# A change to a kernel

A Trainium2 kernel in raw Bass. Each change is traced through the code before it is run; then its result is given, and at the end why.

## The inputs

The reference program's inputs, by name, type and shape:

~~~text
x: float32 [6250, 64]
src: int32 [206250]
dst: int32 [206250]
edge_attr_48: float32 [206250, 48]
edge_type_3: int32 [206250]
L0_gnn_u: float32 [1, 16]
L0_gnn_W1: float32 [112, 256]
L0_gnn_b1: float32 [256]
L0_gnn_W2: float32 [256, 64]
L0_gnn_b2: float32 [64]
L1_gnn_W: float32 [128, 64]
L1_gnn_b: float32 [64]
L2_gnn_W_att: float32 [64, 512]
L2_gnn_att_src: float32 [8, 64]
L2_gnn_att_dst: float32 [8, 64]
L2_gnn_bias_att: float32 [64]
L2_gnn_W1: float32 [64, 128]
L2_gnn_b1: float32 [128]
L2_gnn_W2: float32 [128, 64]
L2_gnn_b2: float32 [64]
L2_gnn_ln1_g: float32 [64]
L2_gnn_ln1_b: float32 [64]
L2_gnn_ln2_g: float32 [64]
L2_gnn_ln2_b: float32 [64]
L3_gnn_W_rel: float32 [3, 64, 64]
L3_gnn_W_self: float32 [64, 64]
L3_gnn_b_self: float32 [64]
~~~

## The kernel

This version passes the check below. Parts that the changes do not touch are left out, as marked.

~~~python
import concourse.bass as bass
from concourse import mybir
from contextlib import ExitStack
f32, i32, bf16 = mybir.dt.float32, mybir.dt.int32, mybir.dt.bfloat16
ALU = mybir.AluOpType
ACT = mybir.ActivationFunctionType
X = mybir.AxisListType.X
P = 128
D = 64
FE = 48
HEADS = 8
HD = HEADS * D
# ... lines 13 to 27 left out
BN = 4
HOTS = 4
GP = 12
# ... lines 31 to 40 left out
    def __init__(self, nc, ctx, name, loops=0):
        self.nc, self.ctx, self.name = nc, ctx, name
# ... lines 43 to 52 left out
    def add(self, engine, fn, kind="c", n=1, join=False):
        self.steps.append((engine, fn, kind, n, join))
    def beside(self, engine, fn, dma=0, lane=0, join=False):
# ... lines 56 to 62 left out
        before = "c"
# ... lines 64 to 102 left out
        for _ in zip(*(c.emit(engine, eng, 0) for c in chains)):
# ... lines 104 to 106 left out
def build(nc, x, src, dst, edge_attr, edge_type, w0a, b0a, w0b, b0b, w1, b1, watt, att_s, att_d, batt, wf1, bf1, wf2,
# ... lines 108 to 113 left out
    HI = NP // P
# ... lines 115 to 130 left out
    HB = HI * BN
    HP = P // 2
# ... lines 133 to 159 left out
    with top:
        def sb(name, shape, dt=f32, ctx=top):
            return ctx.enter_context(nc.sbuf_tensor(name, shape, dt))
# ... lines 163 to 170 left out
        banks = top.enter_context(nc.psum_tensor("banks", [P, 8, 512], f32))
        ps = [banks[:, b, :] for b in range(8)]
# ... lines 173 to 190 left out
        def bc(ap, shape):
            return ap.to_broadcast(shape)
# ... lines 193 to 241 left out
        def tiles(bank, n, w=D):
# ... lines 243 to 324 left out
        def same_a(e, i):
            e.tensor_tensor(same[:, 1:T], dst_i[:, 1:T], dst_i[:, 0:T - 1], ALU.is_equal)
            e.tensor_tensor(same[:, 0:1], dst_i[:, 0:1], prev_d[:, :], ALU.is_equal)
# ... lines 328 to 334 left out
        ch.add(V, lambda e, i: e.tensor_tensor(prevf[:, :], edge_f[:, 1:2], edge_f[:, 2:3], ALU.is_equal))
# ... lines 336 to 349 left out
        both = sb("both", [P, J, D + FE], f32, nd)
        part = sb("part", [P, J, D], f32, nd)
        cum = sb("cum", [P, P], f32, nd)
        before = sb("before", [P, 1], f32, nd)
# ... lines 354 to 449 left out
        def quad_hots(e, i):
            e.tensor_tensor(hot_hi[0:HI, 0, :, :], bc(ps[7][0:HI, 0:KW4].unsqueeze(1), [HI, NC4, KW4]),
                            bc(thru4_f[0:HI, 0, :].unsqueeze(2), [HI, NC4, KW4]), ALU.is_equal)
            return e.tensor_tensor(hot_lo[0:HI, :, :], bc(ps[7][0:HI, 0:P].unsqueeze(1), [HI, NC4, P]),
                                   bc(thru4_f[0:HI, 1, :].unsqueeze(2), [HI, NC4, P]), ALU.is_equal)
# ... lines 455 to 497 left out
        with ExitStack() as ctx:
# ... lines 499 to 551 left out
            with nc.Block() as block:
# ... lines 553 to 649 left out
                def _(e):
# ... lines 651 to 679 left out
                    for a in range(ZA):
                        e.scalar_tensor_tensor(dig_v[:, :, :, a], dig_a, float(a), dig_p, ALU.is_equal, ALU.mult)
# ... lines 682 to 695 left out
                    def spread(hh, h, m):
# ... lines 697 to 701 left out
                        e.tensor_tensor(place0[b], bc(ps[7][:, 0:P].unsqueeze(1), [P, ZA, P]),
                                        bc(dig[h][:, m, 0:ZA].unsqueeze(2), [P, ZA, P]), ALU.is_equal)
                        for n, t in enumerate((pack[h][:, HS + m, :], left0[0][:, m, :], left0[1][:, m, :])):
                            last = e.scalar_tensor_tensor(spread0[b][n], bc(ps[7][:, 0:ZB].unsqueeze(2), [P, ZB, W0]),
                                                          dig[h][:, m, ZA:ZA + 1], bc(t.unsqueeze(1), [P, ZB, W0]),
                                                          ALU.is_equal, ALU.mult)
                        last.then_inc(s_spread, 1)
                    with e.Fori(0, LOOPS) as i:
                        for h in range(2):
# ... lines 711 to 713 left out
                            for k, (lo, hi) in enumerate(GROUPS):
# ... lines 715 to 718 left out
                                for r in range(lo, hi):
                                    e.scalar_tensor_tensor(scr[4 * m + r - lo][:, :], ps[5][:, (r - lo) * P:(r - lo + 1) * P],
                                                           sfs[h][:, r:r + 1], lower[:, :], ALU.is_equal, ALU.mult,
                                                           accum_out=dups[h][:, r:r + 1])
                                e.tensor_tensor(eq[m][:, 0:n, :], ps[5][:, 0:n * P].rearrange("p (r j) -> p r j", j=P),
                                                bc(sfs[h][:, lo:hi].unsqueeze(2), [P, n, P]), ALU.is_equal)\
# ... lines 725 to 730 left out
                            e.tensor_scalar(dups[h][:, :], dups[h][:, :], 0.0, None, ALU.is_equal).then_inc(s_dup, 1)
# ... lines 732 to 746 left out
                def _(e):
# ... lines 748 to 758 left out
                    def negated(hh):
                        e.wait_ge(s_hot, hh * NG + 1)
                        for n, t in enumerate((dlo, dhi)):
                            last = e.activation(away[n][:, :], t[:, bass.ds(hh * HALF, HALF)], ACT.Copy, scale=-1.0)
                        last.then_inc(s_away, 1)
                    def hots(hh, h, k):
# ... lines 765 to 769 left out
                        for n, w in enumerate((P, HI)):
                            for r in range(a, b):
                                last = e.activation(gap[n][:, r - a, :], iota[:, 0:w], ACT.Square, bias=away[n][:, r:r + 1])
                        last.then_inc(s_gap, 1)
                        e.wait_ge(s_gap, hh * NG + k + 1)
                        e.activation(ohlo[h][:, a:b, :], gap[0][:, 0:b - a, :], ACT.Relu, bias=one[:, 0:1], scale=-1.0)
                        e.activation(ohhi[h][:, a:b, :], gap[1][:, 0:b - a, :], ACT.Relu, bias=one[:, 0:1], scale=-1.0)\
# ... lines 777 to 843 left out
        with ExitStack() as ctx:
# ... lines 845 to 871 left out
            with nc.Block() as block:
# ... lines 873 to 894 left out
                def _(e):
# ... lines 896 to 903 left out
                    def scale(s_r, s_v, n, c, to, s_to):
# ... lines 905 to 946 left out
                    for t in range(NCH + 2):
# ... lines 948 to 956 left out
                        if t < NCH:
                            scale(s_rx, s_vx, 0, t, both[:, span(t), 0:D], s_b)
                        if t >= 2:
                            scale(s_ry, s_vy, 1, t - 2, hs[:, span(t - 2), :], s_h)
                @block.scalar
                def _(e):
# ... lines 963 to 967 left out
                    def root(s_v, n, c, s_to):
                        e.wait_ge(s_v, 2 * c + 2)
                        e.activation(var[:, n, span(c)], var[:, n, span(c)], ACT.Sqrt, bias=eps[:, 0:1], scale=1.0 / D)\
# ... lines 971 to 977 left out
                    def relu(c):
                        for k, (a, b) in enumerate(PARTS):
# ... lines 980 to 982 left out
                            for n in range(2):
                                last = e.activation(hid[:, n, a * P:b * P], ps[2 + 2 * k + n][:, 0:(b - a) * P], ACT.Relu,
                                                    bias=b0a_s[:, n:n + 1])
# ... lines 986 to 1089 left out
                            e.wait_ge(s_back, hh + 1)
                            e.tensor_tensor_scan(sums[:, :, :].rearrange("p f r -> p (f r)"),
                                                 keep[:, :, :].rearrange("p f r -> p (f r)"),
                                                 turned[:, :, :].rearrange("p f r -> p (f r)"), 0.0, ALU.mult, ALU.add)\
                             .then_inc(s_scan, 1)
                @block.sync
                def _(e):
                    for h in range(2):
                        e.dma_start(per_edge(run_d)[:, h:h + 1, :], hs[:, 0:1, :]).then_inc(s_st[h], 16)
                    for h in range(2):
                        e.wait_ge(s_st[h], 16)
                    with e.Fori(0, LP) as i:
                        for h in range(2):
                            hh = i * 2 + h
                            e.wait_ge(s_back, hh + 2)
                            e.dma_start(per_edge(run_d)[:, bass.ds(hh * HALF, HALF), :], run[h][:, :, :])\
                             .then_inc(s_st[h], 16)
                    for h in range(2):
                        e.wait_ge(s_st[h], 16 * (LP + 1))
        def collect(ch, res, table, tail, w, stores=()):
            per = 512 // w
            def carry(e, i):
                for j in range(J):
                    last = e.matmul(ps[j // per][:, (j % per) * w:(j % per + 1) * w], link[:, j, :], tail,
                                    start=True, stop=True)
                return last
            ch.beside("tensor", carry)
            ch.add("gpsimd", lambda e, i: [
                e.indirect_dma_start(res[:, j, :], None, table,
                                     bass.IndirectOffsetOnAxis(ap=last_i[:, j:j + 1], axis=0)) for j in range(J)],
                   "sw", J, join=stores)
            ch.add("vector", lambda e, i: e.tensor_tensor(res[:, :, :], res[:, :, :],
                                                          bc(nonempty[:, :].unsqueeze(2), [P, J, w]), ALU.mult))
            def fold(e, i):
                for b in range(-(-J // per)):
                    n = min(per, J - b * per)
                    last = e.tensor_tensor(res[:, b * per:b * per + n, :], res[:, b * per:b * per + n, :],
                                           ps[b][:, 0:n * w].rearrange("p (j f) -> p j f", f=w), ALU.add)
                return last
            ch.add("vector", fold, join=True)
        with ExitStack() as ctx:
            NT = 2 * KW4
            HT = HP - GP
            NQD = HT // 4
            MM = 2 * HI
            CHUNK = [m * MM // (NQD - 1) for m in range(NQD)]
            table = [sb(f"counts{k}", [P, HT, HB], bf16, ctx) for k in range(2)]
            parts4 = sb("h1_parts", [P, HI, 4 * D], bf16, ctx)
            keep = sb("keep_row", [P, KP4], f32, ctx)
            h1c = table[1][:, :, :].rearrange("p k c -> p (k c)").bitcast(f32)[:, 0:HI * D].rearrange("p (h f) -> p h f", f=D)
            h1r = keep[:, 0:HI * D].rearrange("p (h f) -> p h f", f=D)
            grow = [sb(f"gathered_rows{k}", [P, GP, D], f32, ctx) for k in range(2)]
            node_t = [sb(f"gathered_node{k}", [P, GP], f32, ctx) for k in range(2)]
            gidx = [sb(f"gathered_index{k}", [P, GP], i32, ctx) for k in range(2)]
            gnode = [sb(f"gathered_onehot{k}", [P, GP, BN], f32, ctx) for k in range(2)]
            hlo = [sb(f"hot_src_lo{k}", [P, 4, P], bf16, ctx) for k in range(HOTS + 1)]
            hcd = [sb(f"hot_code{k}", [P, 4, HB], bf16, ctx) for k in range(HOTS + 1)]
            cols = sb("columns_bf16", [P, HB], bf16, ctx)
            colf = sb("columns", [P, HB], f32, ctx)
            code = [sb(f"codes{k}", [P, 2, HT], f32, ctx) for k in range(2)]
            w_i = sb("window_digits_i", [P, 2, P], i32, ctx)
            w_f = sb("window_digits", [P, 4, P], f32, ctx)
            w_node = w_f[:, 3, :]
            w_out = sb("window_outside", [P, P], f32, ctx)
            sums = [sb(f"quad_running{k}", [P, BN, HP], f32, ctx) for k in range(2)]
            fold = sb("fold_parts", [P, D], f32, ctx)
            outs = [t[:, 0:BN, :].rearrange("p d f -> p (d f)") for t in run]
            gapc = [sb(f"code_distance{n}", [P, 4, w], bf16, ctx) for n, w in enumerate((P, HB))]
            negc = [sb(f"codes_negated{k}", [P, 2, 4], f32, ctx) for k in range(2)]
            unit = sb("one_for_codes", [P, 1], f32, ctx)
            s_gapc, s_ahot = (sem(f"quad_{n}", retired4) for n in ("code_distances", "onehots_on_act"))
            (s_ld, s_cols, s_split, s_unp, s_wt, s_code, s_hot, s_built, s_evac, s_prod, s_scan, s_post, s_postc, s_zero) = (
                sem(f"quad_{n}", retired4) for n in (
                    "loads", "columns", "parts", "unpacked", "window_t", "codes", "onehots", "built", "evacuated",
                    "product", "scanned", "post", "post_copied", "zeroed"))
            s_st4 = [sem(f"quad_stored{k}", retired4) for k in range(2)]
            s_grow = [[sem(f"quad_rows_gathered{k}_{n}", retired4) for n in range(2)] for k in range(2)]
            s_gidx, s_gnode, s_gsum, s_gpace = (sem(f"quad_{n}", retired4) for n in ("gather_index", "gather_onehot", "gather_summed", "gather_pace"))
            def slot(q):
                return q % HOTS if q < NQD - 1 else HOTS
            assert NQD == 3 * HOTS + 1
            def real(i, s, lag):
                return not isinstance(i, int) or 0 <= 2 * i + s - lag < NT
            def sweep(turn):
                def go(e):
                    for s in range(2):
                        turn(e, 0, s)
                    with e.Fori(0, KW4 - 1) as i:
                        for s in range(2):
                            turn(e, i + 1, s)
                    for s in range(2):
                        turn(e, KW4, s)
                return go
            with nc.Block() as block:
                @block.sync
                def _(e):
                    h1v = h1_d.rearrange("(h l) f -> l h f", l=P)
                    for a, b in ((0, HI // 2), (HI // 2, HI)):
                        e.dma_start(h1c[:, a:b, :], h1v[:, a:b, :]).then_inc(s_ld, 16)
                    e.wait_ge(s_split, 5)
                    e.dma_start(keep[:, :], keep_d.partition_broadcast(P)).then_inc(s_ld, 16)
                    for k in range(2):
                        e.sem_inc(s_st4[k], 16)
                    def turn(e, i, s):
                        if real(i, s, 2):
                            e.wait_ge(s_postc, 2 * i + s)
                            e.dma_start(quad_d[bass.ds((2 * i + s - 2) * HP, HP), :], outs[s][0:HP, :])\
                             .then_inc(s_st4[s], 16)
                    sweep(turn)(e)
                    for k in range(2):
                        e.wait_ge(s_st4[k], 16 * (KW4 + 1))
                @block.gpsimd
                def _(e):
                    e.iota(colf[:, :], [[1, HB]], base=0, channel_multiplier=0, allow_small_or_imprecise_dtypes=True)\
                     .then_inc(s_cols, 1)
                    def gather(i, s):
                        h = 2 * i + s
                        e.wait_ge(s_gidx, h + 1)
                        e.wait_ge(s_gsum, h + 1)
                        e.sem_inc(s_gpace, 1)
                        for u in range(GP):
                            if u > 1:
                                e.wait_ge(s_grow[s][u % 2], i * 8 * GP + 16 * (u // 2))
                                e.sem_inc(s_gpace, 1)
                            e.indirect_dma_start(grow[s][:, u, :], None, h1_d,
                                                 bass.IndirectOffsetOnAxis(ap=gidx[s][:, u:u + 1], axis=0))\
                             .then_inc(s_grow[s][u % 2], 16)
                    with e.Fori(0, KW4) as i:
                        for s in range(2):
                            gather(i, s)
                @block.vector
                def _(e):
                    e.memset(sums[1][:, :, HP - 1], 0.0).then_inc(s_scan, 1)
                    for k in range(2):
                        e.memset(ps[4 + k][D:P, BN * HT:BN * HP], 0.0).then_inc(s_zero, 1)
                    e.tensor_copy(fold[0:D, :], ident[0:D, 0:D]).then_inc(s_zero, 1)
                    e.tensor_copy(fold[D:P, :], ident[D:P, D:P]).then_inc(s_zero, 1)
                    e.memset(parts4[:, :, 3 * D:4 * D], 0.0).then_inc(s_zero, 1)
                    e.memset(unit[:, :], 1.0)
                    e.wait_ge(s_cols, 1)
                    e.tensor_copy(cols[:, :], colf[:, :]).then_inc(s_cols, 1)
                    def unpack(w):
                        k = slice(w * P, (w + 1) * P) if isinstance(w, int) else bass.ds(w * P, P)
                        b = slice(w, w + 1) if isinstance(w, int) else bass.ds(w, 1)
                        e.wait_ge(s_wt, w + 1)
                        e.tensor_scalar(w_node[:, :], dst_w4[:, k], base4[:, b], None, ALU.subtract).then_inc(s_unp, 1)
                        e.tensor_scalar(w_i[:, 0, :], src_w4[:, k], P - 1, None, ALU.bitwise_and).then_inc(s_unp, 1)
                        e.tensor_scalar(w_i[:, 1, :], src_w4[:, k], 7, None, ALU.logical_shift_right).then_inc(s_unp, 1)
                        e.wait_ge(s_unp, w * 6 + 3)
                        e.tensor_scalar(w_out[:, :], w_node[:, :], float(BN) - 0.5, 512.0, ALU.is_gt, ALU.mult)\
                         .then_inc(s_unp, 1)
                        e.tensor_copy(w_f[:, 0, :], w_i[:, 0, :])
                        e.tensor_copy(w_f[:, 2, :], src_w4[:, k])
                        e.scalar_tensor_tensor(w_f[:, 1, :], w_i[:, 1, :], float(BN), w_node[:, :], ALU.mult, ALU.add)\
                         .then_inc(s_unp, 1)
                        e.wait_ge(s_unp, w * 6 + 5)
                        e.tensor_tensor(w_f[:, 1, :], w_f[:, 1, :], w_out[:, :], ALU.add).then_inc(s_unp, 1)
                    def split():
                        e.wait_ge(s_ld, 32)
                        for n in range(3):
                            left = h1r if n else h1c
                            if n:
                                e.wait_ge(s_split, 2 * n)
                            e.tensor_copy(parts4[:, :, n * D:(n + 1) * D], left[:, :, :]).then_inc(s_split, 1)
                            if n < 2:
                                e.wait_ge(s_split, 2 * n + 1)
                                e.tensor_tensor(h1r[:, :, :], left[:, :, :], parts4[:, :, n * D:(n + 1) * D], ALU.subtract)\
                                 .then_inc(s_split, 1)
                    def hots(i, s, q):
                        g = (2 * i + s) * NQD + q
                        e.wait_ge(s_built, g + 1)
                        for u in range(4):
                            n = 4 * q + u
                            e.tensor_scalar(hlo[slot(q)][:, u, :], cols[:, 0:P], code[s][:, 0, n:n + 1], None, ALU.is_equal)
                            last = e.tensor_scalar(hcd[slot(q)][:, u, :], cols[:, :], code[s][:, 1, n:n + 1], None,
                                                   ALU.is_equal)
                        last.then_inc(s_hot, 1)
                    def scan(i, s):
                        h = 2 * i + s
                        e.wait_ge(s_prod, h - 1)
                        e.wait_ge(s_scan, 4 * (h - 2) + 1)
                        e.wait_ge(s_post, h - 1)
                        for d in range(BN):
                            e.tensor_tensor_scan(sums[s][:, d, :], keep[:, bass.ds((h - 2) * HP, HP)],
                                                 ps[4 + s][:, 0:BN * HP].rearrange("p (k d) -> p k d", d=BN)[:, :, d],
                                                 sums[1 - s][:, d, HP - 1:HP], ALU.mult, ALU.add).then_inc(s_scan, 1)
                    for w in range(KW4 // 5):
                        e.wait_ge(s_win4[w], 160)
                    unpack(0)
                    e.wait_ge(s_cols, 2)
                    def turn(e, i, s):
                        if real(i, s, 0):
                            e.wait_ge(s_code, 2 * i + s + 1)
                            for q in range(NQD - 1):
                                hots(i, s, q)
                                if q == 1:
                                    e.wait_ge(s_gsum, 2 * i + s + 1)
                                    e.tensor_tensor(gnode[s][:, :, :], bc(node_t[s][:, :].unsqueeze(2), [P, GP, BN]),
                                                    bc(iota[:, 0:BN].unsqueeze(1), [P, GP, BN]), ALU.is_equal)\
                                     .then_inc(s_gnode, 1)
                                if q == 2 and real(i, s, 2):
                                    scan(i, s)
                                if q == 3 and s == 1 and (not isinstance(i, int) or i + 1 < KW4):
                                    unpack(i + 1)
                        elif real(i, s, 2):
                            scan(i, s)
                        if isinstance(i, int) and i == 0 and s == 0:
                            split()
                        if isinstance(i, int) and i == 0 and s == 1:
                            e.wait_ge(s_ld, 48)
                    for s in range(2):
                        turn(e, 0, s)
                    with e.Fori(0, KW4 - 2) as i:
                        for s in range(2):
                            turn(e, i + 1, s)
                    for s in range(2):
                        turn(e, KW4 - 1, s)
                    for s in range(2):
                        turn(e, KW4, s)
                @block.scalar
                def _(e):
                    e.sem_inc(s_evac, 2)
                    e.sem_inc(s_postc, 1)
                    e.sem_inc(s_ahot, 1)
                    e.wait_ge(s_cols, 2)
                    def codes(i, s, w):
                        e.wait_ge(s_wt, w + 2)
                        e.copy(gidx[s][:, :], ps[7][:, 2 * P + s * HP + HT:2 * P + (s + 1) * HP]).then_inc(s_gidx, 1)
                        e.copy(node_t[s][:, :], ps[7][:, 3 * P + s * HP + HT:3 * P + (s + 1) * HP])
                        e.activation(negc[s][:, :, :], ps[7][:, 0:2 * P].rearrange("p (c k) -> p c k", c=2)
                                     [:, :, s * HP + HT - 4:s * HP + HT], ACT.Copy, scale=-1.0)
                        e.copy(code[s][:, :, :], ps[7][:, 0:2 * P].rearrange("p (c k) -> p c k", c=2)
                               [:, :, s * HP:s * HP + HT]).then_inc(s_code, 1)
                    def distances(i, s, n, lo, hi):
                        h = 2 * i + s
                        if lo == 0:
                            e.wait_ge(s_code, h + 1)
                            e.wait_ge(s_ahot, h + 1)
                        for u in range(lo, hi):
                            last = e.activation(gapc[n][:, u, :], cols[:, 0:(P, HB)[n]], ACT.Square,
                                                bias=negc[s][:, n, u:u + 1])
                        if hi == 4:
                            last.then_inc(s_gapc, 1)
                    def last_hots(i, s, n):
                        h = 2 * i + s
                        e.wait_ge(s_gapc, 2 * h + n + 1)
                        last = e.activation((hlo, hcd)[n][HOTS][:, :, :], gapc[n][:, :, :], ACT.Relu, bias=unit[:, 0:1],
                                            scale=-1.0)
                        if n:
                            last.then_inc(s_ahot, 1)
                    def turn(e, i, s):
                        if real(i, s, 0):
                            for q in range(NQD):
                                if q in (3, 4):
                                    distances(i, s, 0, 2 * (q - 3), 2 * (q - 3) + 2)
                                if q == 5:
                                    last_hots(i, s, 0)
                                if q in (6, 7):
                                    distances(i, s, 1, 2 * (q - 6), 2 * (q - 6) + 2)
                                if q == 8:
                                    last_hots(i, s, 1)
                                g = (2 * i + s) * NQD + q
                                e.wait_ge(s_built, g + HOTS + 1)
                                if q == 0 and isinstance(i, int) and 2 * i + s == 1:
                                    e.wait_ge(s_split, 5)
                                if q == 0 and real(i, s, 2):
                                    e.wait_ge(s_prod, 2 * i + s - 1)
                                e.copy(table[s][:, 4 * q:4 * q + 4, :].rearrange("p (a b) c -> p a (b c)", a=2),
                                       banks[:, (q + s) % 2 * 2:(q + s) % 2 * 2 + 2, 0:2 * HB]).then_inc(s_evac, 1)
                                if q == 2 and s == 0:
                                    codes(i, 1, i)
                                if q == 9 and s == 1 and (not isinstance(i, int) or i + 1 < KW4):
                                    codes(i, 0, i + 1)
                                if q == 11 and real(i, s, 2):
                                    post(i, s)
                        elif real(i, s, 2):
                            post(i, s)
                    def post(i, s):
                        e.wait_ge(s_post, 2 * i + s + 1)
                        e.wait_ge(s_st4[s], 16 * i)
                        e.copy(outs[s][0:HP, :], ps[6][0:HP, 0:BN * D]).then_inc(s_postc, 1)
                    codes(0, 0, 0)
                    for s in range(2):
                        turn(e, 0, s)
                    with e.Fori(0, KW4 - 2) as i:
                        for s in range(2):
                            turn(e, i + 1, s)
                    for s in range(2):
                        turn(e, KW4 - 1, s)
                    for s in range(2):
                        turn(e, KW4, s)
                @block.tensor
                def _(e):
                    e.sem_inc(s_built, HOTS)
                    e.sem_inc(s_wt, 1)
                    e.sem_inc(s_post, 2)
                    e.sem_inc(s_gsum, 2)
                    def windows_t(w):
                        e.wait_ge(s_unp, w * 6 + 6)
                        if not isinstance(w, int) or w:
                            e.wait_ge(s_code, w * 2)
                        for c in range(4):
                            last = e.transpose(ps[7][:, c * P:(c + 1) * P], w_f[:, c, :], ident[:, :])
                        last.then_inc(s_wt, 1)
                    def build(i, s, q):
                        g = (2 * i + s) * NQD + q
                        if q < NQD - 1:
                            e.wait_ge(s_hot, (2 * i + s) * (NQD - 1) + q + 1)
                        else:
                            e.wait_ge(s_ahot, 2 * i + s + 2)
                        e.wait_ge(s_evac, g + 1)
                        for u in range(4):
                            last = e.matmul(ps[(q + s) % 2 * 2 + u // 2][:, u % 2 * HB:(u % 2 + 1) * HB], hlo[slot(q)][:, u, :],
                                            hcd[slot(q)][:, u, :], start=True, stop=True)
                        last.then_inc(s_built, 1)
                    def gathered(i, s):
                        h = 2 * i + s
                        for n in range(2):
                            e.wait_ge(s_grow[1 - s][n], 8 * GP * (i + s))
                        e.wait_ge(s_gnode, h)
                        for u in range(GP):
                            k = HT + u
                            last = e.matmul(ps[4 + 1 - s][0:D, k * BN:(k + 1) * BN], grow[1 - s][:, u, :],
                                            gnode[1 - s][:, u, :], start=True, stop=True)
                        last.then_inc(s_gsum, 1)
                    def product(i, s, c):
                        h = 2 * i + s
                        if c == 0:
                            e.wait_ge(s_evac, h * NQD + 2)
                            e.wait_ge(s_split, 5)
                            e.wait_ge(s_zero, 5)
                            if real(i, s, 3):
                                e.wait_ge(s_scan, 4 * (h - 2) + 1)
                            gathered(i, s)
                        for m in range(CHUNK[c], CHUNK[c + 1]):
                            last = e.matmul(ps[4 + 1 - s][:, 0:BN * HT], parts4[:, m // 2, m % 2 * 2 * D:(m % 2 + 1) * 2 * D],
                                            table[1 - s][:, :, m // 2 * BN:(m // 2 + 1) * BN],
                                            start=(m == 0), stop=(m == MM - 1))
                        if c == NQD - 2:
                            last.then_inc(s_prod, 1)
                    def post(i, s):
                        h = 2 * i + s
                        e.wait_ge(s_scan, 4 * (h - 1) + 1)
                        e.wait_ge(s_postc, h - 1)
                        for d in range(BN):
                            last = e.matmul(ps[6][0:HP, d * D:(d + 1) * D], sums[s][:, d, :], fold[:, :], start=True,
                                            stop=True)
                        last.then_inc(s_post, 1)
                    def turn(e, i, s):
                        if real(i, s, 0):
                            for q in range(NQD):
                                build(i, s, q)
                                if q and real(i, s, 1):
                                    product(i, s, q - 1)
                                if q == 8 and real(i, s, 2):
                                    post(i, s)
                                if q == 7 and s == 1 and (not isinstance(i, int) or i + 1 < KW4):
                                    windows_t(i + 1)
                        else:
                            if real(i, s, 1):
                                for c in range(NQD - 1):
                                    product(i, s, c)
                            if real(i, s, 2):
                                post(i, s)
                    windows_t(0)
                    for s in range(2):
                        turn(e, 0, s)
                    with e.Fori(0, KW4 - 2) as i:
                        for s in range(2):
# ... lines 1459 to 1486 left out
        identb = sb("ident_bf16", [P, P], bf16, maps)
        with ExitStack() as ctx:
# ... lines 1489 to 1503 left out
            spare = [t[:, :, :].rearrange("p r f -> p (r f)") for t in run]
            ones, thru, tilerow = (spare[0][:, k * NB:(k + 1) * NB] for k in range(3))
            junk = [spare[1][:, k * NB:(k + 1) * NB] for k in range(4)]
# ... lines 1507 to 1562 left out
            with nc.Block() as block:
                @block.sync
                def _(e):
# ... lines 1566 to 1589 left out
                    with nc.allow_non_contiguous_dma(reason="the last piece of each unit"):
# ... lines 1591 to 1712 left out
                def _(e):
# ... lines 1714 to 1736 left out
                    def root(c):
                        e.wait_ge(s_var, 2 * c + 1)
                        e.activation(var1[:, span(c)], var1[:, span(c)], ACT.Sqrt, bias=eps1[:, 0:1], scale=1.0 / D)\
# ... lines 1740 to 1783 left out
                def _(e):
# ... lines 1785 to 1832 left out
                    e.tensor_copy(identb[:, :], ident[:, :])
                    heads = hcol[:, :, :].rearrange("p d a -> p (d a)")
                    digit = [t[:, :, :, :].rearrange("p a b h -> p (a b h)") for t in dcol]
                    for r in range(GROUP):
                        e.tensor_scalar(eqh[r][:, :], heads, prow[:, 0, r:r + 1], None, ALU.is_equal).then_inc(s_sel, 1)
                        e.tensor_scalar(eqd[r][:, :], digit[0], prow[:, SPLITS, r:r + 1], None, ALU.is_equal)\
                         .then_inc(s_sel, 1)
                    for n in range(1, SPLITS):
                        e.wait_ge(s_sel, 2 * GROUP + (n - 1) * GROUP)
                        for r in range(GROUP):
                            e.scalar_tensor_tensor(eqh[r][:, :], heads, prow[:, n, r:r + 1], eqh[r][:, :], ALU.is_equal,
                                                   ALU.add).then_inc(s_sel, 1)
                    for r in range(GROUP):
                        e.scalar_tensor_tensor(eqd[r][:, :], digit[1], prow[:, SPLITS + 1, r:r + 1], eqd[r][:, :],
                                               ALU.is_equal, ALU.add).then_inc(s_sel, 1)
# ... lines 1848 to 1869 left out
                    def scale(c):
# ... lines 1871 to 1877 left out
                    for t in range(NCH + 1):
                        if t < NCH:
                            means(t)
                        if t:
                            scale(t - 1)
# ... lines 1883 to 1936 left out
        with ExitStack() as ctx:
# ... lines 1938 to 1942 left out
            spare = [t[:, :, :].rearrange("p r f -> p (r f)") for t in run]
            exp = [t[:, 0:QUAD * P].rearrange("p (r a) -> p r a", a=P) for t in spare]
# ... lines 1945 to 1983 left out
            with nc.Block() as block:
# ... lines 1985 to 2003 left out
                def _(e):
# ... lines 2005 to 2012 left out
                    def logit_tags(i, u, where):
                        j = i * RING + u
                        cols, units = where
                        e.wait_ge(s_there, units)
                        e.wait_ge(s_tag, j + 1)
                        for r in range(QUAD):
                            last = e.copy(tags[u % 2][:, r, 0:SPLITS * HEADS],
                                          flat[:, D + 1:][:, bass.ds(cols[r], ROW - D - 1)].bitcast(bf16))
# ... lines 2021 to 2027 left out
                    def slope(i, u):
                        j = i * RING + u
                        e.wait_ge(s_small, j * SMALL + SMALL + 1)
                        e.activation(lin[u % 2][:, :, :], y8, ACT.Copy, scale=0.2).then_inc(s_slope, 1)
# ... lines 2032 to 2046 left out
                            tags_out(i, u)
                        if real(*at(i, u, -2)):
                            prob_out(*at(i, u, -2))
                        if real(i, u):
                            slope(i, u)
                        if real(*at(i, u, -1)):
                            exps(*at(i, u, -1))
                        if real(*at(i, u, 2)):
                            logit_tags(*at(i, u, 2), where)
                    for u in range(2):
                        logit_tags(0, u, places(0, u))
                    sweep(e, turn, 2)
                @block.tensor
                def _(e):
                    e.sem_inc(s_tag, 2)
                    e.sem_inc(s_y, 2)
                    e.sem_inc(s_turn, 2)
                    e.sem_inc(s_sum, SUMS0)
                    def turn_tags(i, u):
                        j = i * RING + u
                        e.wait_ge(s_neq, j + 1)
                        e.wait_ge(s_as, j + 1)
                        e.wait_ge(s_tagc, j + 1)
                        for h in range(HALFQ):
                            last = e.transpose(ps[0].bitcast(bf16)[:, h * P:(h + 1) * P],
                                               tags[u % 2][:, h * GROUP:(h + 1) * GROUP, :].rearrange("p r c -> p (r c)"),
                                               identb[:, :])
                        last.then_inc(s_tag, 1)
                    def spread(i, u):
                        j = i * RING + u
                        e.wait_ge(s_tagc, j + 2)
                        e.wait_ge(s_small, j * SMALL + 2)
                        for h in range(HALFQ):
                            for r in range(GROUP):
                                last = e.matmul(ps[1 + h][:, r * P:(r + 1) * P], pick[r][:, :], tagt[u % 2][:, h, :],
                                                start=True, stop=True)
                        last.then_inc(s_y, 1)
                    def places(i, u):
                        j = i * RING + u
                        return loaded(place[0:1, bass.ds(j, 1), 0:QUAD].rearrange("n j r -> n (j r)"), mybir.EngineType.PE, 0, LIMIT)
                    def sums(i, u, cols):
                        j = i * RING + u
                        e.wait_ge(s_prob, j + 2)
                        for h in range(HALFQ):
                            e.wait_ge(s_half if h == 0 else s_run, j + 2)
                            for r in range(h * GROUP, (h + 1) * GROUP):
                                last = e.matmul(summed(r), prob[u % 2][:, r, :], flat[:, bass.ds(cols[r], W1)], start=True, stop=True)
                            last.then_inc(s_first if h == 0 else s_sum, 1)
                    def turn_exps(i, u):
                        j = i * RING + u
                        e.wait_ge(s_exp, j + 3)
                        e.wait_ge(s_prob, j + 1)
                        for r in range(QUAD):
                            last = e.transpose(ps[3 + r // GROUP][:, r % GROUP * P:(r % GROUP + 1) * P],
                                               exp[u % 2][:, r, :], ident[:, :])
                        last.then_inc(s_turn, 1)
                    def turn(i, u):
                        cols = places(*at(i, u, -2)) if real(*at(i, u, -2)) else None
                        if real(i, u):
                            spread(i, u)
                        if real(*at(i, u, 1)):
                            turn_tags(*at(i, u, 1))
                        if real(*at(i, u, -2)):
                            sums(*at(i, u, -2), cols)
                        if real(*at(i, u, -1)):
                            turn_exps(*at(i, u, -1))
                    turn_tags(0, 0)
                    sweep(e, turn, 3)
                @block.vector
                def _(e):
                    e.sem_inc(s_small, SMALL)
                    e.memset(best[:, 0:1], 0.0).then_inc(s_wrap, 1)
                    e.sem_inc(s_half, 2)
                    e.memset(kept[RING - 1][:, QUAD - 1, :], 0.0).then_inc(s_run, 2)
                    def node_tags(i, u):
                        j = i * RING + u
                        e.wait_ge(s_tag, j + 1)
                        e.tensor_tensor(tags[u % 2][:, :, SPLITS * HEADS:32].rearrange("p r (d c) -> p r d c", c=4),
                                        bc(slot_node[:, bass.ds(j * QUAD, QUAD), :].unsqueeze(3), [P, QUAD, 2, 4]),
                                        bc(iota[:, 0:4].unsqueeze(1).unsqueeze(1), [P, QUAD, 2, 4]), ALU.not_equal)\
                         .then_inc(s_neq, 1)
                    def small(i, u, n):
                        j = i * RING + u
                        k8 = bass.ds(j * QUAD, QUAD)
                        new, old = best[:, 1 + u * QUAD:1 + (u + 1) * QUAD], best[:, u * QUAD:(u + 1) * QUAD]
                        z, t, d = lin[u % 2], top8[u % 2], drop[u % 2]
                        wide = [P, QUAD, P]
                        n0 = j * SMALL + SMALL
                        if n == 0:
                            e.wait_ge(s_y, j + 3)
                            e.tensor_tensor(y8, y8, bc(att_dst[:, k8].unsqueeze(2), wide), ALU.add)\
                             .then_inc(s_small, 1)
                        elif n == 1:
                            e.wait_ge(s_slope, j + 1)
                            e.tensor_tensor(z[:, :, :], z[:, :, :], y8, ALU.max)\
                             .then_inc(s_small, 1)
                        elif n == 2:
                            e.wait_ge(s_small, n0 + 2)
                            e.tensor_reduce(t[:, :], z[:, :, :], X, ALU.max).then_inc(s_small, 1)
                        elif n == 3:
                            e.wait_ge(s_small, n0 + 3)
                            e.tensor_tensor(t[:, :], t[:, :], self_logit[:, k8], ALU.max).then_inc(s_small, 1)
                        elif n == 4:
                            e.wait_ge(s_small, n0 + 4)
                            if u == 0:
                                e.wait_ge(s_wrap, i + 1)
                            e.tensor_tensor_scan(new, fresh[:, k8], t[:, :], best[:, u * QUAD:u * QUAD + 1],
                                                 ALU.add, ALU.max).then_inc(s_small, 1)
                        else:
                            e.wait_ge(s_small, n0 + 5)
                            e.tensor_copy(new8, new).then_inc(s_small, 1)
                            e.tensor_tensor(d[:, :], old, fresh[:, k8], ALU.add).then_inc(s_small, 1)
                            e.wait_ge(s_small, n0 + 6)
                            e.tensor_tensor(z[:, :, :], z[:, :, :], bc(new8.unsqueeze(2), wide), ALU.subtract)\
                             .then_inc(s_small, 1)
                            e.wait_ge(s_small, n0 + 7)
                            e.tensor_tensor(d[:, :], d[:, :], new, ALU.subtract).then_inc(s_small, 1)
                            if u == RING - 1:
                                e.tensor_copy(best[:, 0:1], best[:, RING * QUAD:RING * QUAD + 1]).then_inc(s_wrap, 1)
                    def maxima(i, u):
                        e.wait_ge(s_kept[u], i * 16 + 16)
                        e.tensor_copy(kept[u][:, :, W1], best[:, 1 + u * QUAD:1 + (u + 1) * QUAD])
# ... lines 2169 to 2374 left out
        with ExitStack() as ctx:
# ... lines 2376 to 2406 left out
            with nc.Block() as block:
# ... lines 2408 to 2519 left out
                def _(e):
# ... lines 2521 to 2525 left out
                    def root(s_from, k, n, c, s_to):
                        e.wait_ge(s_from, k)
                        e.activation(var[:, n, span(c)], var[:, n, span(c)], ACT.Sqrt, bias=eps[:, 0:1], scale=1.0 / D)\
# ... lines 2529 to 2535 left out
                    def relu(c):
                        for k, (a, b) in enumerate(PARTS):
# ... lines 2538 to 2540 left out
                            e.activation(hid[:, a * P:b * P], ps[2 + k][:, 0:(b - a) * P], ACT.Relu, bias=bf1_s[:, 0:1])\
# ... lines 2542 to 2639 left out
        with ExitStack() as ctx:
            g = [sb(f"rows_l3_{h}", [P, HALF, D], f32, ctx) for h in range(2)]
            def before_rows(e):
                e.tensor_scalar(link[:, :, :], link[:, :, :], linkf[:, 0:1], None, ALU.is_equal)
# ... lines 2644 to 2686 left out
~~~

## The check

Each version is built for the chip and then run in the instruction-level simulator with its race detector on. The run must end, and the outputs must be finite and agree with the reference within bounds. A version can fail by a data race, a semaphore race, a deadlock, NaN or inf, wrong values, a read of memory that it has not written, or a refusal by the build. The simulator fills memory that was never written with NaN and refuses most reads of bytes that still belong to an earlier tile.

## Change 1, to the kernel above

~~~diff
--- before.py
+++ after.py
@@ -2100,16 +2100,23 @@
                             last = e.transpose(ps[3 + r // GROUP][:, r % GROUP * P:(r % GROUP + 1) * P],
                                                exp[u % 2][:, r, :], ident[:, :])
                         last.then_inc(s_turn, 1)
+                    def spare():
+                        for _ in range(6):
+                            e.matmul(ps[0][:, P:2 * P], identb[:, :], identb[:, :], start=True, stop=True)
                     def turn(i, u):
                         cols = places(*at(i, u, -2)) if real(*at(i, u, -2)) else None
                         if real(i, u):
                             spread(i, u)
+                            spare()
                         if real(*at(i, u, 1)):
                             turn_tags(*at(i, u, 1))
+                            spare()
                         if real(*at(i, u, -2)):
                             sums(*at(i, u, -2), cols)
+                            spare()
                         if real(*at(i, u, -1)):
                             turn_exps(*at(i, u, -1))
+                            spare()
                     turn_tags(0, 0)
                     sweep(e, turn, 3)
                 @block.vector
~~~

### Trace

1. One hunk, in the tensor-engine function of the edge-attention block.
   - `def spare()` adds six matmuls into `ps[0][:, P:2 * P]`, with `identb` as both operands, `start=True, stop=True`, no wait and no increment.
   - A call follows each of `spread`, `turn_tags`, `sums` and `turn_exps` inside `turn`.
   - Touched: PSUM bank 0, fp32 columns 128 to 255, and reads of `identb`. No semaphore changes.

2. Name and operands. An outer list is also called `spare`, and `exp` is built from it. The new name is local to the tensor function, so the list is not rebound and `exp` keeps its views. `identb` is [128,128] bf16 in SBUF, written by `e.tensor_copy(identb[:, :], ident[:, :])` in the earlier block. `turn_tags` already reads it under that name before the first `spare()`, because `turn_tags(0, 0)` precedes the sweep. The output is 128 fp32 columns, 512 bytes, inside one bank. The matmul is legal.

3. Are bytes of the tag transposes overwritten? `turn_tags` writes `ps[0].bitcast(bf16)[:, h * P:(h + 1) * P]` for h below HALFQ. The constants are left out. A tag row is 32 wide and GROUP rows must fill 128, giving GROUP = 4. `spread` uses `ps[1 + h]` and `turn_exps` uses `ps[3 + r // GROUP]`, which suits HALFQ = 2 and QUAD = 8. The transposes then take 256 bf16 columns, bytes 0 to 511. `spare` takes bytes 512 to 1023. The bytes are disjoint, so the values survive.

4. Can `start=True` damage a partial sum? The Trainium skill's PSUM page says it clears written bits over the whole bank in the written quadrants, not data. The printed users of bank 0 in this block are transposes, which do not accumulate, and each spare matmul is its own group. The six rewrite one place on one engine, and matmuls complete in program order by the TensorE page. No wrong sum follows.

5. Who else accesses bank 0? The transposes must leave PSUM for `tagt`, which `spread` reads in SBUF. `spread` waits `s_tagc` at j + 2, and `turn_tags` waits `s_tagc` at j + 1 before rewriting bank 0. The scalar function calls `tags_out(i, u)`; its body is left out. By its name, the `tagt` operand and the `s_tagc` waits, some non-TensorE engine reads bank 0 after `s_tag` and then raises `s_tagc`.

6. First trip, u = 0. `spread(0, 0)` waits `s_tagc` >= 2, taken as the end of the copy of tile 0. The `spare()` after it finds bank 0 evacuated, and this call is safe. Next `turn_tags(0, 1)`, j = 1, transposes tile 1 into bank 0 and its last instruction raises `s_tag` from 3 to 4. That releases the copy of tile 1. `spare()` comes immediately behind it with no wait.

7. Is that second call ordered with the copy of tile 1? The only tensor-side wait on that copy is `s_tagc` >= 3, in `spread(0, 1)` of the following turn. Between lie six matmuls after `turn_tags`, and further sixes after `sums` and `turn_exps` when those are real. The waits inside those, `s_prob`, `s_half`, `s_run` and `s_exp`, concern tile j - 1 and earlier tiles, so none of them names the copy just released. The copy in turn can start once `s_tag` is 4, which does not depend on any spare matmul behind that `turn_tags`. Nothing orders the two.

8. A middle trip, j = 10: `spread(10)`, safe spare, `turn_tags(11)`, spare beside copy 11, `sums(8)`, spare, `turn_exps(9)`, spare. Three calls remain open against the copy until `spread(11)`. In the last turns `turn_tags` is not real, and its final copy was awaited by the last `spread`, so those spares are quiet.

9. Does disjointness of columns save it? The PSUM page states that a TensorE write and a VectorE or ScalarE read of one bank and quadrant collide even at disjoint columns, and that the guard must be by bank and quadrant. The spare output covers all 128 partitions, hence every quadrant the copy reads.

10. Waits are unchanged, so no cycle or semaphore race is added. The spare columns are written, never read, so no NaN arises. What remains is the bank 0 conflict on every turn with a real `turn_tags`, between the spare matmuls and the tag copy. The unseen copy body is the one uncertainty. The forecast is a data race reported as a PSUM bank conflict.

Verdict before the run: it fails with a data race (chance of passing: 20 in 100).

### Result

The version failed with a data race.

~~~text
PsumBankConflict: PSUM bank conflict (core 0): Activation READ(banks) and the earlier PE WRITE(banks) both use PSUM bank 0, partitions 0-31, and nothing orders them: the earlier instruction is PE instruction #19191 and engine Activation is only synchronized with PE instructions through #19185.
Prior Instruction I-16873 :  PE Matmult out=[dt.float32@banks_set+128:[[4096, 128], [1, 128]]] in=[dt.bfloat16@ident_bf16_set:[[128, 128], [1, 128]], dt.bfloat16@ident_bf16_set:[[128, 128], [1, 128]]] start_tensor_calc=True stop_tensor_calc=True tile_size=(128, 128) tile_position=(0, 0) 
Current Instruction I-14988 : ACT TensorCopy wait:S[l2_logits]>=2 out=[dt.bfloat16@tags_t_l2_1_set:[[256, 128], [1, 256]]] in=[dt.bfloat16@banks_set:[[8192, 128], [1, 256]]]  update:S[l2_tags_copied]++1
~~~

## Trying a fix

Steps 7 and 9 found this fault: PE #19191 is the sixth spare matmul behind the last transpose, taken as #19185, and Activation's copy of bank 0 into `tags_t_l2_1` is ordered only through #19185. Each burst must use a bank its phase already owns and precede that phase's signal.

~~~diff
--- before.py
+++ after.py
@@ -2068,4 +2068,5 @@
                         e.wait_ge(s_as, j + 1)
                         e.wait_ge(s_tagc, j + 1)
+                        spare(ps[0][:, P:2 * P], P)
                         for h in range(HALFQ):
                             last = e.transpose(ps[0].bitcast(bf16)[:, h * P:(h + 1) * P],
@@ -2077,4 +2078,5 @@
                         e.wait_ge(s_tagc, j + 2)
                         e.wait_ge(s_small, j * SMALL + 2)
+                        spare(ps[1][:, 0:P], P)
                         for h in range(HALFQ):
                             for r in range(GROUP):
@@ -2090,4 +2092,6 @@
                         for h in range(HALFQ):
                             e.wait_ge(s_half if h == 0 else s_run, j + 2)
+                            if h == 0:
+                                spare(summed(0), W1)
                             for r in range(h * GROUP, (h + 1) * GROUP):
                                 last = e.matmul(summed(r), prob[u % 2][:, r, :], flat[:, bass.ds(cols[r], W1)], start=True, stop=True)
@@ -2097,25 +2101,22 @@
                         e.wait_ge(s_exp, j + 3)
                         e.wait_ge(s_prob, j + 1)
+                        spare(ps[3][:, 0:P], P)
                         for r in range(QUAD):
                             last = e.transpose(ps[3 + r // GROUP][:, r % GROUP * P:(r % GROUP + 1) * P],
                                                exp[u % 2][:, r, :], ident[:, :])
                         last.then_inc(s_turn, 1)
-                    def spare():
+                    def spare(out, w):
                         for _ in range(6):
-                            e.matmul(ps[0][:, P:2 * P], identb[:, :], identb[:, :], start=True, stop=True)
+                            e.matmul(out, identb[:, :], identb[:, 0:w], start=True, stop=True)
                     def turn(i, u):
                         cols = places(*at(i, u, -2)) if real(*at(i, u, -2)) else None
                         if real(i, u):
                             spread(i, u)
-                            spare()
                         if real(*at(i, u, 1)):
                             turn_tags(*at(i, u, 1))
-                            spare()
                         if real(*at(i, u, -2)):
                             sums(*at(i, u, -2), cols)
-                            spare()
                         if real(*at(i, u, -1)):
                             turn_exps(*at(i, u, -1))
-                            spare()
                     turn_tags(0, 0)
                     sweep(e, turn, 3)
~~~

All four bursts stay. Each now follows the waits that free its phase's bank and precedes the instruction that signals readers, so every reader is ordered after it. In banks 1 and 3 and in `summed(0)` the real writes with their own values replace the spare values. The main risk is the left-out shape of `summed(0)`, likely [P, W1] because the real matmul streams W1 columns. `turn_tags(0, 0)` gains one burst under its existing waits. No semaphore count changes. Chance of passing: 88 in 100.

The patched version passed the check.

The run confirms that the conflict is gone and that the added matmuls fit; the patched version was not run on a chip. It cures the fault. "Each burst must use a bank its phase already owns" is too strong: the burst behind `spread` was already ordered in bank 0 by `s_tagc`. `summed(0)` rested on left-out lines. Given up is each burst's place behind its phase; the other three moves were not tested alone.

## Why change 1 failed

The deciding rule is on the Trainium skill's PSUM page: two engines collide on one bank and 32-partition quadrant whatever the columns. Before the change, the next printed bank 0 write after the transposes was the next `turn_tags`, behind `e.wait_ge(s_tagc, j + 1)`.

A chip would be harmed too where the accesses overlap in time: that page reports `PSUM_COLLISION` with status 1004 and mostly wrong data in the colliding read. Not run on a chip.

The trace in hindsight. The forecast was right, and by the true cause. Step 7 decided it, and step 9 supplied the bank rule.

One false statement is in step 7: "The only tensor-side wait on that copy is `s_tagc` >= 3, in `spread(0, 1)`". `turn_tags` for j = 2 also waits `s_tagc` at j + 1 = 3. It comes later, so the finding stands.

Steps 3 and 5 rested on left-out lines: HALFQ = 2 and GROUP = 4 were inferred, and so was the reader of bank 0. The message settles the reader as an Activation TensorCopy, and its 256 columns fit HALFQ = 2.

To carry over. When filler matmuls are added in unused columns of a PSUM bank, check every other engine's access to that bank and quadrant for an ordering wait, since disjoint columns do not prevent a collision.
